# A change to a kernel

A Trainium2 kernel in raw Bass. Each change is traced through the code before it is run; then its result is given, and at the end why.

## The inputs

The reference program's inputs, by name, type and shape:

~~~text
L0_attn_x: float32 [2, 4096, 256]
L0_attn_norm_w: float32 [256]
L0_attn_in_proj_w: float32 [1024, 256]
L0_attn_conv_w: float32 [512, 1, 4]
L0_attn_conv_b: float32 [512]
L0_attn_x_proj_w: float32 [48, 512]
L0_attn_dt_proj_w: float32 [512, 16]
L0_attn_dt_proj_b: float32 [512]
L0_attn_A_log: float32 [512, 16]
L0_attn_D_param: float32 [512]
L0_attn_out_proj_w: float32 [256, 512]
L0_ffn_gate_w: float32 [8, 256]
L0_ffn_w1: float32 [8, 512, 256]
L0_ffn_w2: float32 [8, 256, 512]
L0_ffn_w3: float32 [8, 512, 256]
~~~

## The kernel

This version passes the check below. Parts that the changes do not touch are left out, as marked.

~~~python
from contextlib import ExitStack
import concourse.bass as bass
from concourse import mybir
F32 = mybir.dt.float32
ALU = mybir.AluOpType
ACT = mybir.ActivationFunctionType
AX = mybir.AxisListType
P = 128
LN_EPS = 1e-5
RMS_EPS = 1.1920928955078125e-07
JITTER2 = 0.02
def wait(eng, sem, value):
    if not isinstance(value, int) or value > 0:
        eng.wait_ge(sem, value)
def at_col(table, i):
    return table[:, i:i + 1] if isinstance(i, int) else table[:, bass.ds(i, 1)]
def build(nc, x, norm_w, inT_d, conv_w, conv_b, xpT_d, dtT_d, dt_b, A_log, D_par, outT_d, gwT_d, w1T_d, w2T_d, w3T_d, out):
    BATCH, SEQ, DM = x.shape
    DI = conv_w.shape[0]
    TAPS = conv_w.shape[2]
    NS = A_log.shape[1]
    R = dtT_d.shape[0]
    E = gwT_d.shape[1]
    HID = w1T_d.shape[2]
    T = 256
    NT = T // P
    KD = DM // P
    CH = DI // P
    IC = HID // P
    U = CH * NS // 2
    assert U == 32 and BATCH == 2 and NT == 2
    ROWS = R + 2 * NS
    HALO = TAPS - 1
    JB = JB_ = SEQ // T
    RING = 4
    TILES = BATCH * SEQ // P
    SLOTTED = TILES * 2 + E
    J0 = 3
    PER = 11
    NSTATS = TILES + 6
    W_STEP = J0 - 1
    NTILES = 2 * TILES + E - 1
    LAST = 2 * TILES + E - 1 - PER * (JB_ - 1 - J0)
    with ExitStack() as ctx:
        def sb(name, shape, dt=F32):
            return ctx.enter_context(nc.sbuf_tensor(name, shape, dt))
        def psum(name, shape, dt=F32):
            return ctx.enter_context(nc.psum_tensor(name, shape, dt))
        def sem(name):
            return ctx.enter_context(nc.semaphore(name))
        W = sb("W", [P, 3 * E * KD * HID])
        part = E * KD * HID
        w1 = W[:, 0:part].rearrange("p (e k i) -> p e k i", e=E, k=KD)
        w3 = W[:, part:2 * part].rearrange("p (e k i) -> p e k i", e=E, k=KD)
        w2 = W[:, 2 * part:3 * part].rearrange("p (e k h) -> p e k h", e=E, k=IC)
        gy = W[:, 0:8 * 2 * DM].rearrange("p (r w d) -> p r w d", r=8, w=2)
        mo = W[:, part:part + 4 * NT * DM].rearrange("p (r t d) -> p r t d", r=4, t=NT)
        xall = W[:, 0:2 * part].rearrange("p (t d) -> p t d", t=TILES)
        scratch = [W[:, 2 * part + i * 1024:2 * part + (i + 1) * 1024] for i in range(8)]
        inT = sb("inT", [P, KD, 2 * DI])
        outT = sb("outT", [P, CH, DM])
        xpT = sb("xpT", [P, CH, ROWS])
        dtT = sb("dtT", [R, DI])
        gwT = sb("gwT", [P, KD, E])
        nw = sb("nw", [P, KD])
        cw = sb("cw", [P, CH, TAPS])
        cb = sb("cb", [P, CH])
        dtb = sb("dtb", [P, CH])
        dpar = sb("dpar", [P, CH])
        hdpar = sb("hdpar", [P, CH])
        alog = sb("alog", [P, CH, NS])
        aexp = sb("aexp", [P, CH, NS])
        nega = sb("nega", [P, CH, NS])
        ident = sb("ident", [P, P])
        ones = sb("ones", [P, P])
        below = sb("below", [P, P])
        mhalf = sb("mhalf", [P, TILES])
        mean = sb("mean", [P, TILES])
        var = sb("var", [P, TILES])
        rstd = sb("rstd", [P, TILES])
        rs = sb("rs", [P, TILES])
        gate = sb("gate", [P, 2 * TILES])
        slot = sb("slot", [P, 2 * TILES], mybir.dt.uint32)
        small = sb("small", [P, 8, E])
        smalli = sb("smalli", [P, 2, E], mybir.dt.int32)
        eid = sb("eid", [P, SLOTTED], mybir.dt.int32)
        xraw = sb("xraw", [P, NT, DM])
        tmpA = sb("tmpA", [P, CH, T])
        tmpB = sb("tmpB", [P, CH, T])
        xr = tmpA[:, 0:2, :]
        xn = tmpB[:, 0:2, :]
        xrT = sb("xrT", [P, 2, KD, T])
        xs = sb("xs", [P, CH, HALO + T])
        halo = sb("halo", [P, 2, CH, HALO])
        u2 = sb("u2", [P, 2, CH, T])
        delta = sb("delta", [P, 2, CH, T])
        xdbc = sb("xdbc", [ROWS, T])
        dA = sb("dA", [P, 2, 2, T])
        bc = sb("bc", [P, 2, 2, 2, T])
        dbu = sb("dbu", [P, RING, 2, T])
        prod = sb("prod", [P, RING, 2, T])
        carry = sb("carry", [P, 2, CH, NS])
        skip = sb("skip", [P, 2, CH, T])
        oacc = sb("oacc", [P, 2, NT, DM])
        xt = sb("xt", [P, DM])
        xtT = sb("xtT", [P, KD, P])
        ha = sb("ha", [P, HID])
        haT = sb("haT", [P, IC, P])
        yo = sb("yo", [P, DM])
        zs = sb("zs", [P, CH, T])
        res = sb("res", [P, NT, DM])
        YS = psum("YS", [P, CH, T])
        G = psum("G", [P, 2, 2, HID])
        FA = psum("FA", [P, 2, T])
        FB = psum("FB", [P, 2, T])
        bc_dram = nc.dram_tensor("bc_dram", (2, 2, NS, T), F32).ap()
        xbuf = nc.dram_tensor("xbuf", (SLOTTED * P, DM), F32).ap()
        ybuf = nc.dram_tensor("ybuf", (NTILES * P, DM), F32).ap()
        mamba_dram = nc.dram_tensor("mamba_dram", (BATCH, SEQ, DM), F32).ap()
        (s_ld, s_par, s_prep, s_id, s_x, s_xn, s_oinit, s_tr, s_xT, s_xsmm, s_zmm, s_xs,
         s_halo, s_conv, s_tu, s_u, s_xpmm, s_xdbc, s_bcst, s_dtmm, s_abs, s_rel, s_et, s_ln,
         s_w1, s_sp, s_delta, s_du, s_skip, s_da, s_dbu, s_scan, s_carry, s_prod, s_sum, s_tz,
         s_z, s_ysum, s_y, s_omm, s_res, s_mamba, s_zsrc, s_zfill, s_stats, s_rstd, s_nrm, s_ptr,
         s_pev, s_plg, s_lg, s_nd, s_rexp, s_route, s_tot, s_cnt, s_slot, s_disp, s_w, s_xt,
         s_xtr, s_xtT, s_h1, s_h3, s_th, s_a2, s_ha, s_hatr, s_haT, s_y2, s_yo, s_yst,
         s_comb, s_iota, s_pair) = [sem(n) for n in """s_ld s_par s_prep s_id s_x s_xn s_oinit s_tr s_xT
            s_xsmm s_zmm s_xs s_halo s_conv s_tu s_u s_xpmm s_xdbc s_bcst s_dtmm s_abs s_rel s_et s_ln s_w1 s_sp
            s_delta s_du s_skip s_da s_dbu s_scan s_carry s_prod s_sum s_tz s_z
            s_ysum s_y s_omm s_res s_mamba
            s_zsrc s_zfill s_stats s_rstd s_nrm s_ptr s_pev s_plg s_lg s_nd s_rexp s_route s_tot s_cnt s_slot s_disp
            s_w s_xt s_xtr s_xtT s_h1 s_h3 s_th s_a2 s_ha s_hatr s_haT s_y2 s_yo s_yst s_comb s_iota s_pair""".split()]
        s_bc = [sem(f"s_bc{i}") for i in range(2)]
        s_xall = [sem(f"s_xall{i}") for i in range(8)]
# ... lines 134 to 138 left out
        bnst = scratch[2][:, 0:TILES * 6].rearrange("p (t k) -> p t k", k=6)
        pxT = W[:, 2 * part + 6 * 1024:2 * part + 7 * 1024].rearrange("p (k d t) -> p k d t", k=2, d=KD)
        LG = YS[:, 0:2, :].rearrange("p c t -> p (c t)").rearrange("p (t e) -> p t e", e=E)
        x_v = x.rearrange("b (j t p) d -> b j p t d", p=P, t=NT)
        mamba_v = mamba_dram.rearrange("b (j t p) d -> b j p t d", p=P, t=NT)
        out_v = out.rearrange("b (j t p) d -> b j p t d", p=P, t=NT)
        NPREP = KD + 5
        def number(j, b):
            return j * 2 + b
        def before(j, b, k=1):
            for _ in range(k):
                j, b = (j, 0) if b else (j - 1, 1)
                if isinstance(j, int) and j < 0:
                    return None
            return j, b
        def after(j, b):
            j, b = (j, 1) if b == 0 else (j + 1, 0)
            return None if isinstance(j, int) and j >= JB else (j, b)
        def lagged(j, b, v, lag, per=32):
            if v >= lag:
                return (j, b), v - lag
            blk = before(j, b)
            return blk and (blk, v - lag + per)
        def run(eng, step):
            for j in range(J0 + 1):
                step(j, 0)
                step(j, 1)
            with eng.Fori(J0 + 1, JB - 1) as j:
                step(j, 0)
                step(j, 1)
            step(JB - 1, 0)
            step(JB - 1, 1)
        def tiles_at(j, b, v, stage):
            known = isinstance(j, int)
            for k in range(PER):
                at = k * 2 * U // PER + stage
                if at == U * b + v and not (known and (j < J0 or j == JB - 1 and k >= LAST)):
                    return (j - J0) * PER + k, k
                if at - 2 * U == U * b + v and not (known and j <= J0):
                    return (j - J0 - 1) * PER + k, k
            return None
        SHIFT = 3
        SLOTS = {"gate_y": (3, 3), "normalise": (2, 2)}
        for name, v in (("out", 4), ("result", 7), ("transpose", 6), ("copy_xT", 7), ("xs", 9), ("copy_xs", 10),
                        ("conv", 11), ("tanh_u", 13), ("silu_u", 14), ("x_proj", 15), ("copy_xdbc", 16),
                        ("dt", 17), ("abs", 18), ("relu", 20), ("exp", 20), ("w_1", 21), ("softplus", 22),
                        ("delta", 25)):
            SLOTS[name] = (v, v + SHIFT)
        SLOTS |= {"z": (24, 26), "tanh_z": (26, 28), "silu_z": (27, 29)}
        PAIRED = (0, 2)
        XT, XT_COPY, H1, H3, TANH, A2, MULT, HT, HT_COPY, Y, YO = 0, 1, 2, 4, 4, 5, 6, 7, 8, 9, 10
        def bank_before(g, k):
            return g - (2 if k >= 2 else 1 + k if PER % 2 and k == 0 else 3 if PER % 2 else 2)
        def due(name, b, v, parts=1):
            k = v - SLOTS[name][b]
            return k + 1 if 0 <= k < parts else 0
        block = ctx.enter_context(nc.Block())
        @block.sync
        def _(sp):
            def load_x(j, b):
                n = number(j, b)
                wait(sp, s_xn, 4 * n)
                wait(sp, s_oinit, n)
                sp.dma_start(xraw[:, :, :], x_v[b, j]).then_inc(s_x, 16)
            def store_bc(j, b):
                n = number(j, b)
                sp.wait_ge(s_xdbc, n + 1)
                wait(sp, s_prod, 32 * (n - 1))
                sp.dma_start(bc_dram[b].rearrange("k s t -> (k s) t"), xdbc[R:ROWS, :]).then_inc(s_bcst, 16)
# ... lines 208 to 214 left out
            def store_out(j, b):
                sp.wait_ge(s_res, number(j, b) + 1)
                sp.dma_start(mamba_v[b, j], res[:, :, :]).then_inc(s_mamba, 16)
            def load_tile(g):
                wait(sp, s_xtr, g)
                src = xbuf.rearrange("(g p) d -> g p d", p=P)
                sp.dma_start(xt[:, :], src[g]).then_inc(s_xt, 16)
            def store_tile(g):
                sp.wait_ge(s_yo, g + 1)
                sp.dma_start(ybuf.rearrange("(g p) d -> g p d", p=P)[g], yo[:, :]).then_inc(s_yst, 16)
# ... lines 225 to 232 left out
            sp.dma_start(cw[:, :, :], conv_w.rearrange("(c p) o k -> p c (o k)", p=P)).then_inc(s_par, 16)
            sp.dma_start(alog[:, :, :], A_log.rearrange("(c p) s -> p c s", p=P)).then_inc(s_par, 16)
            sp.dma_start(gwT[:, :, :], gwT_d.rearrange("(k p) e -> p k e", p=P)).then_inc(s_par, 16)
            sp.dma_start(xpT[:, :, :], xpT_d.rearrange("(c p) r -> p c r", p=P)).then_inc(s_par, 16)
# ... lines 237 to 246 left out
            def step(j, b):
                nxt = after(j, b)
                prv = before(j, b)
                for v in range(32):
                    if v % 4 == 0 and v < 28:
                        load_bc(j, b, v // 4 + 1)
                    if v == 28 and nxt:
                        load_bc(*nxt, 0)
                    if due("transpose", b, v) and nxt and after(*nxt):
                        load_x(*after(*nxt))
                    if due("result", b, v - 1) and prv:
                        store_out(*prv)
                    if due("copy_xdbc", b, v - 1) and nxt:
                        store_bc(*nxt)
                    if isinstance(j, int) and j == W_STEP and b == 0 and v == 0:
                        sp.wait_ge(s_slot, 2)
                        sp.wait_ge(s_disp, 16 * 2 * TILES)
                        for e in range(E):
                            sp.dma_start(w1[:, e], w1T_d[e].rearrange("(k p) i -> p k i", p=P)).then_inc(s_w, 16)
                            sp.dma_start(w3[:, e], w3T_d[e].rearrange("(k p) i -> p k i", p=P)).then_inc(s_w, 16)
                            sp.dma_start(w2[:, e], w2T_d[e].rearrange("(k p) h -> p k h", p=P)).then_inc(s_w, 16)
                        load_tile(0)
                    if (at := tiles_at(j, b, v, XT + 1)) and not (isinstance(at[0], int) and at[0] == NTILES - 1):
                        load_tile(at[0] + 1)
                    if at := tiles_at(j, b, v, YO):
                        store_tile(at[0])
# ... lines 273 to 289 left out
        def _(pool):
            def rstd_chain():
                done = 0
                def link(ins):
                    nonlocal done
                    done += 1
                    ins.then_inc(s_rstd, 1)
                    pool.wait_ge(s_rstd, done)
                a, c = scratch[6][:, 0:TILES], scratch[6][:, TILES:2 * TILES]
                pool.wait_ge(s_stats, NSTATS)
                link(pool.tensor_scalar(a, var[:, :], LN_EPS, None, ALU.add))
                link(pool.tensor_tensor(rstd[:, :], a, mhalf[:, :], ALU.pow))
                link(pool.tensor_tensor(a, var[:, :], rstd[:, :], ALU.mult))
                link(pool.tensor_tensor(c, a, rstd[:, :], ALU.mult))
                link(pool.tensor_scalar(a, c, RMS_EPS, None, ALU.add))
                link(pool.tensor_tensor(c, a, mhalf[:, :], ALU.pow))
                link(pool.tensor_tensor(rs[:, :], rstd[:, :], c, ALU.mult))
            def dispatch(i):
                if i == 0:
                    pool.wait_ge(s_slot, 1)
                    pool.wait_ge(s_zfill, 16 * (SLOTTED // (RING * 2)))
                    pool.wait_ge(s_nrm, TILES)
                pool.indirect_dma_start(xbuf[:, :], bass.IndirectOffsetOnAxis(ap=slot[:, i:i + 1], axis=0),
                                        xall[:, i % TILES, :], None).then_inc(s_disp, 16)
            def gather(i):
                if i == 0:
# ... lines 316 to 319 left out
                for w in range(2):
                    q = w * TILES + i
                    pool.indirect_dma_start(gy[:, i % 8, w, :], None, ybuf[:, :],
                                            bass.IndirectOffsetOnAxis(ap=slot[:, q:q + 1], axis=0)
                                            ).then_inc(s_gat[i % 8], 16)
            def sum_init(j, b):
                n = number(j, b)
                pool.wait_ge(s_xn, 4 * n + 2)
                wait(pool, s_res, n - 1)
                pool.tensor_tensor(oacc[:, b], xraw[:, :, :], xn, ALU.add).then_inc(s_oinit, 1)
            def softplus_sum(j, b):
                n = number(j, b)
                pool.wait_ge(s_w1, n + 1)
                pool.wait_ge(s_ln, n + 1)
                pool.tensor_tensor(tmpB[:, :, :], tmpB[:, :, :], tmpA[:, :, :], ALU.subtract).then_inc(s_sp, 1)
                pool.wait_ge(s_sp, 2 * n + 1)
                pool.tensor_tensor(tmpA[:, :, :], tmpB[:, :, :], zs[:, :, :], ALU.add).then_inc(s_sp, 1)
            def make_dbu(blk, v):
                (j, b), (s, c) = blk, divmod(v, CH)
                n = number(j, b)
                if v == 0:
                    pool.wait_ge(s_du, n + 1)
                if c == 0:
                    pool.wait_ge(s_bc[s % 2], 16 * (4 * n + s // 2 + 1))
                wait(pool, s_prod, 32 * n + v + 1 - RING)
                wait(pool, s_carry, 32 * n + v + 1 - RING)
                pool.tensor_tensor(dbu[:, v % RING],
                                   u2[:, b, c, :].unsqueeze(1).to_broadcast([P, 2, T]),
                                   bc[:, s % 2, 0], ALU.mult).then_inc(s_dbu, 1)
            def add_pair(blk, v):
                (j, b), c = blk, v % CH
                if c not in PAIRED:
                    return
                pool.wait_ge(s_prod, 32 * number(j, b) + v + 1)
                pool.tensor_tensor(prod[:, v % RING, 0], prod[:, v % RING, 0], prod[:, v % RING, 1],
                                   ALU.add).then_inc(s_pair, 1)
            pool.memset(ident[:, :], 0.0).then_inc(s_id, 1)
            pool.wait_ge(s_id, 1)
            pool.affine_select(out=ident[:, :], in_=ident[:, :], compare_op=ALU.not_equal, fill=1.0, base=0,
                               pattern=[[-1, P]], channel_multiplier=1).then_inc(s_id, 1)
            pool.memset(ones[:, :], 1.0).then_inc(s_id, 1)
            pool.wait_ge(s_id, 3)
            pool.affine_select(out=below[:, :], in_=ones[:, :], compare_op=ALU.is_gt, fill=0.0, base=0,
                               pattern=[[1, P]], channel_multiplier=-1).then_inc(s_id, 1)
            pool.iota(eid[:, :], [[1, SLOTTED]], base=0, channel_multiplier=0).then_inc(s_iota, 1)
            pool.memset(mhalf[:, :], -0.5).then_inc(s_id, 1)
            pool.memset(halo[:, :, :, :], 0.0).then_inc(s_id, 1)
            pool.memset(carry[:, :, :, :], 0.0).then_inc(s_id, 1)
            pool.memset(prod[:, :, :, :], 0.0).then_inc(s_zsrc, 1)
            rstd_chain()
            sum_init(0, 0)
            softplus_sum(0, 0)
            make_dbu((0, 0), 0)
            make_dbu((0, 0), 1)
            def step(j, b):
                nxt = after(j, b)
                prv = before(j, b)
                for v in range(32):
                    if v < 30:
                        make_dbu((j, b), v + 2)
                    elif nxt:
                        make_dbu(nxt, v - 30)
                    if u := lagged(j, b, v, 2):
                        add_pair(*u)
                    i = 32 * number(j, b) + v
                    if isinstance(i, int) and i < 2 * TILES:
                        dispatch(i)
                    if due("result", b, v - 2) and nxt:
                        sum_init(*nxt)
                    if due("softplus", b, v) and nxt:
                        softplus_sum(*nxt)
            run(pool, step)
            add_pair((JB - 1, 1), 30)
            add_pair((JB - 1, 1), 31)
            for i in range(TILES):
                gather(i)
        @block.scalar
        def _(act):
            def dispatch_T(i, k):
                act.wait_ge(s_ptr, 2 * i + k + 1)
                wait(act, s_plg, 4 * (i - 1) + 4)
                act.copy(pxT[:, k], (FB if k else FA)[:, :, :]).then_inc(s_pev, 1)
            def evacuate_rT(j, b):
                n = number(j, b)
                act.wait_ge(s_tr, n + 1)
                wait(act, s_zmm, 2 * (n - 1))
                act.copy(xrT[:, b], FB[:, :, :]).then_inc(s_xT, 1)
            def logits():
                act.wait_ge(s_plg, TILES)
                act.copy(lg[:, :, :], LG).then_inc(s_lg, 1)
                act.activation(lgabs[:, :, :], LG, ACT.Abs).then_inc(s_lg, 1)
            def route_exp():
                act.wait_ge(s_nd, 1)
                act.activation(scratch[3], scratch[3], ACT.Exp, scale=-1.0).then_inc(s_rexp, 1)
            def tile_step(j, b, v):
                if at := tiles_at(j, b, v, XT_COPY):
                    g, k = at
                    act.wait_ge(s_xtr, g + 1)
                    wait(act, s_h3, g)
                    act.copy(xtT[:, :, :], FB[:, 0, :].rearrange("p (k t) -> p k t", k=KD)).then_inc(s_xtT, 1)
                if at := tiles_at(j, b, v, TANH):
                    g, k = at
                    act.wait_ge(s_h1, g + 1)
                    wait(act, s_hatr, g)
                    act.activation(ha[:, :], G[:, k % 2, 0, :], ACT.Tanh, scale=0.5).then_inc(s_th, 1)
                if at := tiles_at(j, b, v, HT_COPY):
                    g, k = at
                    act.wait_ge(s_hatr, g + 1)
                    wait(act, s_y2, g)
                    act.copy(haT[:, :, :], G[:, k % 2, 0, :].rearrange("p (k t) -> p k t", k=IC)).then_inc(s_haT, 1)
                if at := tiles_at(j, b, v, YO):
                    g, k = at
                    act.wait_ge(s_y2, g + 1)
                    wait(act, s_yst, 16 * g)
                    act.copy(yo[:, :], G[:, k % 2, 1, 0:DM]).then_inc(s_yo, 1)
            def halo_in(j, b):
                n = number(j, b)
                wait(act, s_conv, 16 * n)
                wait(act, s_halo, 2 * n)
                act.copy(xs[:, :, 0:HALO], halo[:, b]).then_inc(s_halo, 1)
            def halo_out(j, b):
                n = number(j, b)
                act.wait_ge(s_xs, 2 * n + 2)
                act.wait_ge(s_halo, 2 * n + 1)
                act.copy(halo[:, b], xs[:, :, T:T + HALO]).then_inc(s_halo, 1)
            def copy_xs(j, b, q):
# ... lines 446 to 448 left out
                wait(act, s_halo, 2 * n)
                src = FB if q else FA
                act.copy(xs[:, 2 * q:2 * q + 2, HALO:HALO + T], src[:, :, :]).then_inc(s_xs, 1)
            def tanh_u(j, b):
                n = number(j, b)
                act.wait_ge(s_conv, 16 * n + 16)
                act.wait_ge(s_oinit, n + 1)
                act.activation(tmpB[:, :, :], tmpA[:, :, :], ACT.Tanh, scale=0.5).then_inc(s_tu, 1)
            def skip_term(j, b):
                n = number(j, b)
                act.wait_ge(s_u, n + 1)
                wait(act, s_y, n - 1)
                for c in range(CH):
                    i = act.mul(skip[:, b, c, :], u2[:, b, c, :], hdpar[:, c:c + 1])
                i.then_inc(s_skip, 1)
            def copy_xdbc(j, b):
                n = number(j, b)
                act.wait_ge(s_xpmm, n + 1)
                wait(act, s_dtmm, 2 * n)
                wait(act, s_bcst, 16 * n)
                act.copy(xdbc[:, :], FA[0:ROWS, 0, :]).then_inc(s_xdbc, 1)
            def abs_dt(j, b, q):
                n = number(j, b)
                act.wait_ge(s_dtmm, 2 * n + q + 1)
                act.wait_ge(s_u, n + 1)
                src = FA if q else FB
                for k in range(2):
                    i = act.activation(tmpA[:, 2 * q + k, :], src[:, k, :], ACT.Abs,
                                       bias=dtb[:, 2 * q + k:2 * q + k + 1])
                i.then_inc(s_abs, 1)
            def exp_ln(j, b):
                n = number(j, b)
                act.wait_ge(s_abs, 2 * n + 2)
                act.activation(tmpB[:, :, :], tmpA[:, :, :], ACT.Exp, scale=-1.0).then_inc(s_et, 1)
                act.wait_ge(s_et, n + 1)
                wait(act, s_omm, NT * (n - 1))
                act.activation(zs[:, :, :], tmpB[:, :, :], ACT.Ln, bias=1.0).then_inc(s_ln, 1)
            def tanh_z(j, b, q):
                n = number(j, b)
                act.wait_ge(s_zmm, 2 * n + q + 1)
                if after(j, b):
                    act.wait_ge(s_sp, 2 * (n + 1) + 2)
                act.activation(tmpB[:, 2 * q:2 * q + 2, :], (FA if q else FB)[:, :, :], ACT.Tanh,
                               scale=0.5).then_inc(s_tz, 1)
            def make_da(blk, v):
                (j, b), (s, c) = blk, divmod(v, CH)
                n = number(j, b)
                if v == 0:
                    act.wait_ge(s_delta, n + 1)
                wait(act, s_scan, 32 * n + v - 1)
                for k in range(2):
                    i = act.activation(dA[:, v % 2, k, :], delta[:, b, c, :], ACT.Exp,
                                       scale=nega[:, c, 2 * s + k:2 * s + k + 1])
                i.then_inc(s_da, 1)
            def keep_carry(blk, v):
                (j, b), (s, c) = blk, divmod(v, CH)
                act.wait_ge(s_scan, 32 * number(j, b) + v + 1)
                act.copy(carry[:, b, c, 2 * s:2 * s + 2], dbu[:, v % RING, :, T - 1]).then_inc(s_carry, 1)
            act.wait_ge(s_par, 16 * 11)
            act.activation(aexp[:, :, :], alog[:, :, :], ACT.Exp).then_inc(s_prep, 1)
            for k in range(2):
                dispatch_T(0, k)
            with act.Fori(1, TILES // 4) as i:
                for k in range(2):
                    dispatch_T(i, k)
            logits()
            route_exp()
            evacuate_rT(0, 0)
            act.wait_ge(s_id, 7)
            halo_in(0, 0)
            copy_xs(0, 0, 0)
            copy_xs(0, 0, 1)
            halo_out(0, 0)
            tanh_u(0, 0)
            copy_xdbc(0, 0)
            act.wait_ge(s_prep, NPREP)
            skip_term(0, 0)
            abs_dt(0, 0, 0)
            abs_dt(0, 0, 1)
            exp_ln(0, 0)
            make_da((0, 0), 0)
            def step(j, b):
                nxt = after(j, b)
                for v in range(32):
                    if v < 31:
                        make_da((j, b), v + 1)
                    elif nxt:
                        make_da(nxt, 0)
                    if u := lagged(j, b, v, 1):
                        keep_carry(*u)
                    tile_step(j, b, v)
                    if nxt:
                        if due("copy_xT", b, v):
                            evacuate_rT(*nxt)
                        if due("copy_xs", b, v):
                            halo_in(*nxt)
                        if q := due("copy_xs", b, v, 2):
                            copy_xs(*nxt, q - 1)
                            if q == 2:
                                halo_out(*nxt)
                        if due("tanh_u", b, v):
                            tanh_u(*nxt)
                        if due("copy_xdbc", b, v):
                            copy_xdbc(*nxt)
                            skip_term(*nxt)
                        if q := due("abs", b, v, 2):
                            abs_dt(*nxt, q - 1)
                        if due("exp", b, v):
                            exp_ln(*nxt)
                    if q := due("tanh_z", b, v, 2):
                        tanh_z(j, b, q - 1)
            run(act, step)
            keep_carry((JB - 1, 1), 31)
        @block.vector
        def _(dve):
            def stats():
                done = 0
                def link(ins):
                    nonlocal done
                    done += 1
                    ins.then_inc(s_stats, 1)
                    dve.wait_ge(s_stats, TILES + done)
                for g in range(8):
                    dve.wait_ge(s_xall[g], 16 * 4)
                    for j in range(g // 2 * 4, g // 2 * 4 + 4):
                        for t in range(NT):
                            i = (2 * j + g % 2) * NT + t
                            dve.bn_stats(bnst[:, i, :], xall[:, i, :]).then_inc(s_stats, 1)
                dve.wait_ge(s_stats, TILES)
                a, c = scratch[7][:, 0:TILES], scratch[7][:, TILES:2 * TILES]
                link(dve.tensor_tensor(a, bnst[:, :, 1], bnst[:, :, 4], ALU.add))
                link(dve.tensor_scalar(mean[:, :], a, 0.5, None, ALU.mult))
                link(dve.tensor_tensor(a, bnst[:, :, 1], bnst[:, :, 4], ALU.subtract))
                link(dve.scalar_tensor_tensor(out=c, in0=a, scalar=0.25, in1=a, op0=ALU.mult, op1=ALU.mult))
                link(dve.tensor_tensor(a, bnst[:, :, 2], bnst[:, :, 5], ALU.add))
                link(dve.scalar_tensor_tensor(out=var[:, :], in0=a, scalar=1.0 / DM, in1=c, op0=ALU.mult, op1=ALU.add))
            def normalise_all(i):
                for t in range(4):
                    q = 4 * i + t
                    row = xall[:, q, :] if isinstance(q, int) else xall[:, bass.ds(q, 1), :].rearrange("p a d -> p (a d)")
                    dve.tensor_scalar(row, row, at_col(mean, q), at_col(rstd, q),
                                      ALU.subtract, ALU.mult).then_inc(s_nrm, 1)
            def normalise(j, b):
                n = number(j, b)
# ... lines 593 to 595 left out
                for dst, scale in ((xn, rstd), (xr, rs)):
                    for t in range(NT):
                        q = NT * n + t
                        dve.tensor_scalar(dst[:, t, :], xraw[:, t, :], at_col(mean, q), at_col(scale, q),
                                          ALU.subtract, ALU.mult).then_inc(s_xn, 1)
            done = 0
            def link(ins):
                nonlocal done
                done += 1
                ins.then_inc(s_route, 1)
                dve.wait_ge(s_route, done)
            def four(i):
                return scratch[i].rearrange("p (w t e) -> p w t e", w=2, e=E)
            def route():
# ... lines 610 to 623 left out
                link(dve.tensor_tensor(diff, vb, lgb, ALU.subtract))
                dve.tensor_scalar(scratch[3], scratch[2], 0.0, None, ALU.max).then_inc(s_nd, 1)
                link(dve.tensor_tensor(equal, lgb, vb, ALU.is_equal))
                link(dve.tensor_tensor(keep, abb, vb, ALU.max))
# ... lines 628 to 646 left out
            def place():
# ... lines 648 to 682 left out
                dve.wait_ge(s_slot, 1)
                dve.tensor_scalar(eid[:, :], scratch[3][:, 0:SLOTTED], float(E - 1), None, ALU.min).then_inc(s_slot, 1)
            def tile_a2(j, b, v):
                if at := tiles_at(j, b, v, A2):
                    g, k = at
                    dve.wait_ge(s_th, g + 1)
                    dve.scalar_tensor_tensor(out=ha[:, :], in0=ha[:, :], scalar=1.0, in1=G[:, k % 2, 0, :],
                                             op0=ALU.add, op1=ALU.mult).then_inc(s_a2, 1)
            def tile_ha(j, b, v):
                if at := tiles_at(j, b, v, MULT):
                    g, k = at
                    dve.wait_ge(s_h3, g + 1)
                    dve.wait_ge(s_a2, g + 1)
                    dve.tensor_tensor(ha[:, :], ha[:, :], G[:, k % 2, 1, :], ALU.mult).then_inc(s_ha, 1)
# ... lines 697 to 707 left out
            def conv(j, b, q):
# ... lines 709 to 713 left out
                for k in range(TAPS):
                    for c in (2 * q, 2 * q + 1):
                        src = xs[:, c, k:k + T]
                        if k == 0:
                            i = dve.tensor_scalar(tmpA[:, c, :], src, cw[:, c, 0:1], cb[:, c:c + 1], ALU.mult, ALU.add)
                        else:
                            dve.wait_ge(s_conv, 16 * n + 8 * q + 2 * (k - 1) + c % 2 + 1)
                            i = dve.scalar_tensor_tensor(out=tmpA[:, c, :], in0=src, scalar=cw[:, c, k:k + 1],
                                                         in1=tmpA[:, c, :], op0=ALU.mult, op1=ALU.add)
                        i.then_inc(s_conv, 1)
            def silu_u(j, b):
                n = number(j, b)
                dve.wait_ge(s_tu, n + 1)
                wait(dve, s_dbu, 32 * (n - 1))
                dve.scalar_tensor_tensor(out=u2[:, b], in0=tmpB[:, :, :], scalar=1.0, in1=tmpA[:, :, :],
                                         op0=ALU.add, op1=ALU.mult).then_inc(s_u, 1)
            def relu_dt(j, b, q):
                n = number(j, b)
                dve.wait_ge(s_abs, 2 * n + q + 1)
                wait(dve, s_da, 32 * (n - 1))
                src = FA if q else FB
                for k in range(2):
                    c = 2 * q + k
                    i = dve.tensor_scalar(delta[:, b, c, :], src[:, k, :], dtb[:, c:c + 1], 0.0, ALU.add, ALU.max)
                i.then_inc(s_rel, 1)
            def w_minus_1(j, b):
                n = number(j, b)
                dve.wait_ge(s_et, n + 1)
                dve.tensor_scalar(tmpA[:, :, :], tmpB[:, :, :], 1.0, -1.0, ALU.add, ALU.add).then_inc(s_w1, 1)
            def make_delta(j, b):
                n = number(j, b)
                dve.wait_ge(s_sp, 2 * n + 2)
                dve.wait_ge(s_rel, 2 * n + 2)
                dve.tensor_tensor(delta[:, b], delta[:, b], tmpA[:, :, :], ALU.add).then_inc(s_delta, 1)
                dve.wait_ge(s_delta, n + 1)
                dve.wait_ge(s_skip, n + 1)
                dve.wait_ge(s_xpmm, n + 1)
                dve.scalar_tensor_tensor(out=u2[:, b], in0=delta[:, b], scalar=0.5, in1=u2[:, b],
                                         op0=ALU.mult, op1=ALU.mult).then_inc(s_du, 1)
            def scan(j, b, v):
                s, c = divmod(v, CH)
                g = 32 * number(j, b) + v
                dve.wait_ge(s_da, g + 1)
                dve.wait_ge(s_dbu, g + 1)
                wait(dve, s_carry, g + 1 - 64)
                for k in range(2):
                    i = dve.tensor_tensor_scan(dbu[:, v % RING, k, :], dA[:, v % 2, k, :], dbu[:, v % RING, k, :],
                                               carry[:, b, c, 2 * s + k:2 * s + k + 1], ALU.mult, ALU.add)
                i.then_inc(s_scan, 1)
            def times_c(blk, v):
                (j, b), (s, c) = blk, divmod(v, CH)
                n = number(j, b)
                g = 32 * n + v
                dve.wait_ge(s_scan, g + 1)
                if c == 0:
                    dve.wait_ge(s_bc[s % 2], 16 * (4 * n + s // 2 + 1))
                if isinstance(g, int) and g == 0:
                    dve.wait_ge(s_zfill, 16 * (SLOTTED // (RING * 2)))
                wait(dve, s_sum, g + 1 - RING)
                dve.tensor_tensor(prod[:, v % RING], dbu[:, v % RING], bc[:, s % 2, 1], ALU.mult).then_inc(s_prod, 1)
            def silu_z(j, b, q):
                n = number(j, b)
                dve.wait_ge(s_tz, 2 * n + q + 1)
                dve.scalar_tensor_tensor(out=zs[:, 2 * q:2 * q + 2, :], in0=tmpB[:, 2 * q:2 * q + 2, :], scalar=1.0,
                                         in1=(FA if q else FB)[:, :, :], op0=ALU.add, op1=ALU.mult).then_inc(s_z, 1)
            def gate_y(j, b):
                n = number(j, b)
                dve.wait_ge(s_sum, 32 * (n + 1))
                for c in range(0, CH, 2):
                    i = dve.tensor_tensor(skip[:, b, c:c + 2, :], YS[:, c:c + 2, :], skip[:, b, c:c + 2, :], ALU.add)
                i.then_inc(s_ysum, 1)
                dve.wait_ge(s_ysum, n + 1)
                dve.wait_ge(s_z, 2 * n + 2)
                dve.tensor_tensor(zs[:, :, :], skip[:, b], zs[:, :, :], ALU.mult).then_inc(s_y, 1)
            def result(j, b):
                n = number(j, b)
                dve.wait_ge(s_omm, NT * (n + 1))
                dve.wait_ge(s_oinit, n + 1)
                wait(dve, s_mamba, 16 * n)
                dve.tensor_tensor(res[:, :, :], FA[:, :, :], oacc[:, b], ALU.add).then_inc(s_res, 1)
            dve.wait_ge(s_par, 16 * 11)
            for k in range(KD):
                dve.tensor_scalar(inT[:, k, :], inT[:, k, :], nw[:, k:k + 1], None, ALU.mult).then_inc(s_prep, 1)
            dve.tensor_scalar(xpT[:, :, :], xpT[:, :, :], 0.5, None, ALU.mult).then_inc(s_prep, 1)
            dve.tensor_scalar(outT[:, :, :], outT[:, :, :], 0.5, None, ALU.mult).then_inc(s_prep, 1)
            dve.tensor_scalar(hdpar[:, :], dpar[:, :], 0.5, None, ALU.mult).then_inc(s_prep, 1)
            dve.wait_ge(s_prep, 6)
            dve.tensor_scalar(nega[:, :, :], aexp[:, :, :], -1.0, None, ALU.mult).then_inc(s_prep, 1)
            dve.wait_ge(s_id, 7)
            stats()
            dve.wait_ge(s_rstd, 7)
            normalise(0, 0)
            normalise_all(0)
            with dve.Fori(1, TILES // 4) as i:
                normalise_all(i)
            route()
            place()
# ... lines 811 to 817 left out
            def step(j, b):
                nxt = after(j, b)
                prv = before(j, b)
                for v in range(32):
                    tile_a2(j, b, v)
                    scan(j, b, v)
                    if u := lagged(j, b, v, 1):
                        times_c(*u)
                    tile_ha(j, b, v)
                    if nxt:
                        if due("normalise", b, v):
                            normalise(*nxt)
                        if q := due("conv", b, v, 2):
                            conv(*nxt, q - 1)
                        if due("silu_u", b, v):
                            silu_u(*nxt)
                        if q := due("relu", b, v, 2):
                            relu_dt(*nxt, q - 1)
                        if due("w_1", b, v):
                            w_minus_1(*nxt)
                        if due("delta", b, v):
                            make_delta(*nxt)
                    if prv:
                        if due("gate_y", b, v):
                            gate_y(*prv)
                        if due("result", b, v):
                            result(*prv)
                    if q := due("silu_z", b, v, 2):
                        silu_z(j, b, q - 1)
# ... lines 847 to 854 left out
        def _(pe):
# ... lines 856 to 864 left out
            def dispatch_T(i):
                pe.wait_ge(s_nrm, 4 * i + 4)
                for k in range(2):
                    wait(pe, s_pev, 2 * (i - 1) + k + 1)
                    for t in range(2):
                        q = 4 * i + 2 * k + t
                        for d in range(KD):
                            o = pe.transpose((FB if k else FA)[:, d, t * P:(t + 1) * P],
                                             xall[:, q, d * P:(d + 1) * P], ident[:, :])
                    o.then_inc(s_ptr, 1)
# ... lines 875 to 891 left out
            def xs_mm(j, b, q):
                n = number(j, b)
                pe.wait_ge(s_xT, n + 1)
                if q == 0:
                    wait(pe, s_res, n - 1)
                else:
                    fb_free()
                in_proj(j, b, q, 0).then_inc(s_xsmm, 1)
# ... lines 900 to 915 left out
            def dt_mm(j, b, q):
# ... lines 917 to 921 left out
                for k in range(2):
                    c = 2 * q + k
                    i = pe.matmul((FA if q else FB)[:, k, :], dtT[:, c * P:(c + 1) * P], xdbc[0:R, :],
                                  start=True, stop=True)
                i.then_inc(s_dtmm, 1)
            def fb_free():
                if tile[0] is not None:
                    wait(pe, s_xtT, tile[0] + 1)
            def sum_states(blk, v):
                (j, b), (s, c) = blk, divmod(v, CH)
                n = number(j, b)
                paired = c in PAIRED
                if paired:
                    pe.wait_ge(s_pair, len(PAIRED) * (8 * n + s) + PAIRED.index(c) + 1)
                else:
                    pe.wait_ge(s_prod, 32 * n + v + 1)
                if v == 0:
                    wait(pe, s_ysum, n)
                for k in range(1 if paired else 2):
                    i = pe.matmul(YS[:, c, :], ident[:, :], prod[:, v % RING, k, :],
                                  start=(s == 0 and k == 0 and c % 2 == 0), stop=(s == NS // 2 - 1 and (paired or k == 1)),
                                  skip_group_check=True)
                i.then_inc(s_sum, 1)
            tile = [None]
            def expert_of(g):
                col = eid[0:1, g:g + 1] if isinstance(g, int) else eid[0:1, bass.ds(g, 1)]
                return pe.value_load(col, min_val=0, max_val=E - 1)
            def tile_step(j, b, v):
                if at := tiles_at(j, b, v, XT):
                    g, k = at
                    pe.wait_ge(s_xt, 16 * (g + 1))
                    wait(pe, s_xtT, g)
                    fb_last_front(j, b, v)
                    for c in range(KD):
                        i = pe.transpose(FB[:, 0, c * P:(c + 1) * P], xt[:, c * P:(c + 1) * P], ident[:, :])
                    i.then_inc(s_xtr, 1)
                    tile[0] = g
                if at := tiles_at(j, b, v, H1):
                    g, k = at
                    if isinstance(g, int) and g == 0:
                        pe.wait_ge(s_w, 16 * 3 * E)
                        pe.wait_ge(s_slot, 2)
                    e = expert_of(g)
                    pe.wait_ge(s_xtT, g + 1)
                    wait(pe, s_haT, bank_before(g, k) + 1)
                    for c in range(KD):
                        i = pe.matmul(G[:, k % 2, 0, :], xtT[:, c, :], w1[:, bass.ds(e, 1), c, :].rearrange("p a i -> p (a i)"),
                                      start=(c == 0), stop=(c == KD - 1))
                    i.then_inc(s_h1, 1)
                if at := tiles_at(j, b, v, H3):
                    g, k = at
                    e = expert_of(g)
                    wait(pe, s_yo, bank_before(g, k) + 1)
                    for c in range(KD):
                        i = pe.matmul(G[:, k % 2, 1, :], xtT[:, c, :], w3[:, bass.ds(e, 1), c, :].rearrange("p a i -> p (a i)"),
                                      start=(c == 0), stop=(c == KD - 1))
                    i.then_inc(s_h3, 1)
                if at := tiles_at(j, b, v, HT):
                    g, k = at
                    pe.wait_ge(s_ha, g + 1)
                    for c in range(IC):
                        i = pe.transpose(G[:, k % 2, 0, c * P:(c + 1) * P], ha[:, c * P:(c + 1) * P], ident[:, :])
                    i.then_inc(s_hatr, 1)
                if at := tiles_at(j, b, v, Y):
                    g, k = at
                    e = expert_of(g)
                    pe.wait_ge(s_haT, g + 1)
                    for c in range(IC):
                        i = pe.matmul(G[:, k % 2, 1, 0:DM], haT[:, c, :], w2[:, bass.ds(e, 1), c, :].rearrange("p a h -> p (a h)"),
                                      start=(c == 0), stop=(c == IC - 1))
                    i.then_inc(s_y2, 1)
# ... lines 993 to 1023 left out
            pe.matmul(FA[:, 0, 0:E], below[:, :], small[:, 1, :], start=True, stop=True)
            pe.matmul(FA[:, 0, E:2 * E], ones[:, :], small[:, 1, :], start=True, stop=True).then_inc(s_cnt, 1)
            pe.wait_ge(s_slot, 1)
            pe.wait_ge(s_prep, NPREP)
            xs_mm(0, 0, 0)
            xs_mm(0, 0, 1)
# ... lines 1030 to 1032 left out
            def step(j, b):
                nxt = after(j, b)
                prv = before(j, b)
                if b == 0:
                    tile[0] = (j - J0) * PER - 1 if not isinstance(j, int) or j > J0 else None
                for v in range(32):
                    if u := lagged(j, b, v, 3):
                        sum_states(*u)
                    tile_step(j, b, v)
                    if prv and (t := due("out", b, v, NT)):
                        out_mm(*prv, t - 1)
                    if nxt:
                        if due("transpose", b, v):
                            transpose_x(*nxt)
                        if q := due("xs", b, v, 2):
                            xs_mm(*nxt, q - 1)
                        if due("x_proj", b, v):
                            xproj_mm(*nxt)
                        if due("dt", b, v):
                            dt_mm(*nxt, 0)
                            dt_mm(*nxt, 1)
                    if q := due("z", b, v, 2):
                        z_mm(j, b, q - 1)
# ... lines 1056 to 1061 left out
def kernel(**inputs):
# ... lines 1063 to 1066 left out
    def a(name):
        return _np.asarray(inputs[name])
    def per_partition(name):
        return a(name).reshape(-1, P).T
# ... lines 1071 to 1080 left out
    for name, v in given.items():
        v = _np.ascontiguousarray(v)
        arrays[f"in_{name}_dram"] = v
        args.append(nc.dram_tensor(f"in_{name}_dram", v.shape, _mybir.dt.from_np(v.dtype), kind="ExternalInput").ap())
    shape = given["x"].shape
    args.append(nc.dram_tensor("out_0_dram", shape, _mybir.dt.float32, kind="ExternalOutput").ap())
# ... lines 1087 to 1090 left out
~~~

## The check

Each version is built for the chip and then run in the instruction-level simulator with its race detector on. The run must end, and the outputs must be finite and agree with the reference within bounds. A version can fail by a data race, a semaphore race, a deadlock, NaN or inf, wrong values, a read of memory that it has not written, or a refusal by the build. The simulator fills memory that was never written with NaN and refuses most reads of bytes that still belong to an earlier tile. The race detector takes semaphore waits and drains, with what follows from them, as order. Queue order serves between TensorE's matmuls and transposes, except in the row-tile case below; on another engine it does not order a compute instruction's write after an earlier compute instruction's read, whatever the distance. It also counts as data races, when nothing orders them, two engines on one PSUM bank and 32-partition quadrant, reads included; two matmuls from different row tiles of one tiling mode into one bank and quadrant; and two Pool instructions in which different Q7 cores both read or both write the same 16 partitions, the cores being counted from each operand's start partition. A wait on an engine's compute instruction covers its earlier compute instructions. Most reads of SBUF or PSUM bytes last written under another tensor's name are refused, padding included.

## Change 1, to the kernel above

~~~diff
--- before.py
+++ after.py
@@ -69,11 +69,8 @@
         dpar = sb("dpar", [P, CH])
         hdpar = sb("hdpar", [P, CH])
         alog = sb("alog", [P, CH, NS])
-        aexp = sb("aexp", [P, CH, NS])
-        nega = sb("nega", [P, CH, NS])
+        nega = alog
         ident = sb("ident", [P, P])
-        ones = sb("ones", [P, P])
-        below = sb("below", [P, P])
         mhalf = sb("mhalf", [P, TILES])
         mean = sb("mean", [P, TILES])
         var = sb("var", [P, TILES])
@@ -95,7 +92,7 @@
         u2 = sb("u2", [P, 2, CH, T])
         delta = sb("delta", [P, 2, CH, T])
         xdbc = sb("xdbc", [ROWS, T])
-        dA = sb("dA", [P, 2, 2, T])
+        dA = sb("dA", [P, RING, 2, T])
         bc = sb("bc", [P, 2, 2, 2, T])
         dbu = sb("dbu", [P, RING, 2, T])
         prod = sb("prod", [P, RING, 2, T])
@@ -104,6 +101,8 @@
         oacc = sb("oacc", [P, 2, NT, DM])
         xt = sb("xt", [P, DM])
         xtT = sb("xtT", [P, KD, P])
+        ones = xtT[:, 0, :]
+        below = xtT[:, 1, :]
         ha = sb("ha", [P, HID])
         haT = sb("haT", [P, IC, P])
         yo = sb("yo", [P, DM])
@@ -182,10 +181,13 @@
         for name, v in (("out", 4), ("result", 7), ("transpose", 6), ("copy_xT", 7), ("xs", 9), ("copy_xs", 10),
                         ("conv", 11), ("tanh_u", 13), ("silu_u", 14), ("x_proj", 15), ("copy_xdbc", 16),
                         ("dt", 17), ("abs", 18), ("relu", 20), ("exp", 20), ("w_1", 21), ("softplus", 22),
-                        ("delta", 25)):
+                        ("skip", 23), ("delta", 26)):
             SLOTS[name] = (v, v + SHIFT)
         SLOTS |= {"z": (24, 26), "tanh_z": (26, 28), "silu_z": (27, 29)}
         PAIRED = (0, 2)
+        PAIR_FROM = 4
+        def paired_at(j, b, c):
+            return c in PAIRED and not (isinstance(j, int) and number(j, b) < PAIR_FROM)
         XT, XT_COPY, H1, H3, TANH, A2, MULT, HT, HT_COPY, Y, YO = 0, 1, 2, 4, 4, 5, 6, 7, 8, 9, 10
         def bank_before(g, k):
             return g - (2 if k >= 2 else 1 + k if PER % 2 and k == 0 else 3 if PER % 2 else 2)
@@ -327,13 +329,15 @@
                 pool.wait_ge(s_xn, 4 * n + 2)
                 wait(pool, s_res, n - 1)
                 pool.tensor_tensor(oacc[:, b], xraw[:, :, :], xn, ALU.add).then_inc(s_oinit, 1)
-            def softplus_sum(j, b):
-                n = number(j, b)
-                pool.wait_ge(s_w1, n + 1)
+            def softplus_sum(j, b, part):
+                n = number(j, b)
+                if part == 1:
+                    pool.wait_ge(s_w1, n + 1)
+                    pool.tensor_tensor(tmpA[:, :, :], tmpB[:, :, :], tmpA[:, :, :], ALU.subtract).then_inc(s_sp, 1)
+                    return
                 pool.wait_ge(s_ln, n + 1)
-                pool.tensor_tensor(tmpB[:, :, :], tmpB[:, :, :], tmpA[:, :, :], ALU.subtract).then_inc(s_sp, 1)
                 pool.wait_ge(s_sp, 2 * n + 1)
-                pool.tensor_tensor(tmpA[:, :, :], tmpB[:, :, :], zs[:, :, :], ALU.add).then_inc(s_sp, 1)
+                pool.tensor_tensor(tmpA[:, :, :], tmpA[:, :, :], zs[:, :, :], ALU.add).then_inc(s_sp, 1)
             def make_dbu(blk, v):
                 (j, b), (s, c) = blk, divmod(v, CH)
                 n = number(j, b)
@@ -348,7 +352,7 @@
                                    bc[:, s % 2, 0], ALU.mult).then_inc(s_dbu, 1)
             def add_pair(blk, v):
                 (j, b), c = blk, v % CH
-                if c not in PAIRED:
+                if not paired_at(j, b, c):
                     return
                 pool.wait_ge(s_prod, 32 * number(j, b) + v + 1)
                 pool.tensor_tensor(prod[:, v % RING, 0], prod[:, v % RING, 0], prod[:, v % RING, 1],
@@ -368,7 +372,8 @@
             pool.memset(prod[:, :, :, :], 0.0).then_inc(s_zsrc, 1)
             rstd_chain()
             sum_init(0, 0)
-            softplus_sum(0, 0)
+            softplus_sum(0, 0, 1)
+            softplus_sum(0, 0, 2)
             make_dbu((0, 0), 0)
             make_dbu((0, 0), 1)
             def step(j, b):
@@ -386,8 +391,8 @@
                         dispatch(i)
                     if due("result", b, v - 2) and nxt:
                         sum_init(*nxt)
-                    if due("softplus", b, v) and nxt:
-                        softplus_sum(*nxt)
+                    if (due("softplus", b, v) or due("softplus", b, v - 2)) and nxt:
+                        softplus_sum(*nxt, 1 if due("softplus", b, v) else 2)
             run(pool, step)
             add_pair((JB - 1, 1), 30)
             add_pair((JB - 1, 1), 31)
@@ -476,10 +481,12 @@
                     i = act.activation(tmpA[:, 2 * q + k, :], src[:, k, :], ACT.Abs,
                                        bias=dtb[:, 2 * q + k:2 * q + k + 1])
                 i.then_inc(s_abs, 1)
-            def exp_ln(j, b):
+            def exp_dt(j, b):
                 n = number(j, b)
                 act.wait_ge(s_abs, 2 * n + 2)
                 act.activation(tmpB[:, :, :], tmpA[:, :, :], ACT.Exp, scale=-1.0).then_inc(s_et, 1)
+            def ln_dt(j, b):
+                n = number(j, b)
                 act.wait_ge(s_et, n + 1)
                 wait(act, s_omm, NT * (n - 1))
                 act.activation(zs[:, :, :], tmpB[:, :, :], ACT.Ln, bias=1.0).then_inc(s_ln, 1)
@@ -495,9 +502,9 @@
                 n = number(j, b)
                 if v == 0:
                     act.wait_ge(s_delta, n + 1)
-                wait(act, s_scan, 32 * n + v - 1)
+                wait(act, s_scan, 32 * n + v + 1 - RING)
                 for k in range(2):
-                    i = act.activation(dA[:, v % 2, k, :], delta[:, b, c, :], ACT.Exp,
+                    i = act.activation(dA[:, v % RING, k, :], delta[:, b, c, :], ACT.Exp,
                                        scale=nega[:, c, 2 * s + k:2 * s + k + 1])
                 i.then_inc(s_da, 1)
             def keep_carry(blk, v):
@@ -505,7 +512,7 @@
                 act.wait_ge(s_scan, 32 * number(j, b) + v + 1)
                 act.copy(carry[:, b, c, 2 * s:2 * s + 2], dbu[:, v % RING, :, T - 1]).then_inc(s_carry, 1)
             act.wait_ge(s_par, 16 * 11)
-            act.activation(aexp[:, :, :], alog[:, :, :], ACT.Exp).then_inc(s_prep, 1)
+            act.activation(nega[:, :, :], alog[:, :, :], ACT.Exp).then_inc(s_prep, 1)
             for k in range(2):
                 dispatch_T(0, k)
             with act.Fori(1, TILES // 4) as i:
@@ -525,15 +532,17 @@
             skip_term(0, 0)
             abs_dt(0, 0, 0)
             abs_dt(0, 0, 1)
-            exp_ln(0, 0)
+            exp_dt(0, 0)
+            ln_dt(0, 0)
             make_da((0, 0), 0)
+            make_da((0, 0), 1)
             def step(j, b):
                 nxt = after(j, b)
                 for v in range(32):
-                    if v < 31:
-                        make_da((j, b), v + 1)
+                    if v < 30:
+                        make_da((j, b), v + 2)
                     elif nxt:
-                        make_da(nxt, 0)
+                        make_da(nxt, v - 30)
                     if u := lagged(j, b, v, 1):
                         keep_carry(*u)
                     tile_step(j, b, v)
@@ -550,11 +559,14 @@
                             tanh_u(*nxt)
                         if due("copy_xdbc", b, v):
                             copy_xdbc(*nxt)
-                            skip_term(*nxt)
                         if q := due("abs", b, v, 2):
                             abs_dt(*nxt, q - 1)
                         if due("exp", b, v):
-                            exp_ln(*nxt)
+                            exp_dt(*nxt)
+                        if due("exp", b, v - 1):
+                            ln_dt(*nxt)
+                        if due("skip", b, v):
+                            skip_term(*nxt)
                     if q := due("tanh_z", b, v, 2):
                         tanh_z(j, b, q - 1)
             run(act, step)
@@ -757,7 +769,7 @@
                 dve.wait_ge(s_dbu, g + 1)
                 wait(dve, s_carry, g + 1 - 64)
                 for k in range(2):
-                    i = dve.tensor_tensor_scan(dbu[:, v % RING, k, :], dA[:, v % 2, k, :], dbu[:, v % RING, k, :],
+                    i = dve.tensor_tensor_scan(dbu[:, v % RING, k, :], dA[:, v % RING, k, :], dbu[:, v % RING, k, :],
                                                carry[:, b, c, 2 * s + k:2 * s + k + 1], ALU.mult, ALU.add)
                 i.then_inc(s_scan, 1)
             def times_c(blk, v):
@@ -798,7 +810,7 @@
             dve.tensor_scalar(outT[:, :, :], outT[:, :, :], 0.5, None, ALU.mult).then_inc(s_prep, 1)
             dve.tensor_scalar(hdpar[:, :], dpar[:, :], 0.5, None, ALU.mult).then_inc(s_prep, 1)
             dve.wait_ge(s_prep, 6)
-            dve.tensor_scalar(nega[:, :, :], aexp[:, :, :], -1.0, None, ALU.mult).then_inc(s_prep, 1)
+            dve.tensor_scalar(nega[:, :, :], nega[:, :, :], -1.0, None, ALU.mult).then_inc(s_prep, 1)
             dve.wait_ge(s_id, 7)
             stats()
             dve.wait_ge(s_rstd, 7)
@@ -930,9 +942,9 @@
             def sum_states(blk, v):
                 (j, b), (s, c) = blk, divmod(v, CH)
                 n = number(j, b)
-                paired = c in PAIRED
+                paired = paired_at(j, b, c)
                 if paired:
-                    pe.wait_ge(s_pair, len(PAIRED) * (8 * n + s) + PAIRED.index(c) + 1)
+                    pe.wait_ge(s_pair, len(PAIRED) * (NS // 2 * (n - PAIR_FROM) + s) + PAIRED.index(c) + 1)
                 else:
                     pe.wait_ge(s_prod, 32 * n + v + 1)
                 if v == 0:
~~~

### Trace

1. Hunks in order.
 - `nega = alog`; `aexp`, `ones`, `below` removed as tensors.
 - `dA` goes from 2 to RING = 4 slots.
 - `ones`, `below` become `xtT[:, 0, :]`, `xtT[:, 1, :]`.
 - SLOTS gains "skip" (23, 26); "delta" moves from 25 to 26, so (26, 29).
 - `PAIR_FROM = 4` and `paired_at`: blocks 0 to 3 skip the Pool pre-add (`s_pair`, `prod`, YS).
 - `softplus_sum` splits into two parts two v apart and works in `tmpA` only (`s_sp`).
 - `exp_ln` splits into `exp_dt` and `ln_dt` (`s_et`, `s_ln`).
 - `make_da` runs two steps ahead, with a new `s_scan` wait.
 - The Exp and the times -1 run in place on `nega`.
 - `skip_term` moves from the copy_xdbc slot to its own.
 - `scan` reads `dA[:, v % RING]`.
 - `sum_states` counts `s_pair` from block 4.

2. Shapes. U == 32 = CH*NS//2. The views fix the rest: CH 4, NS 16, T 256, DM 256, KD 2, HID 512, E 8, TILES 64, and part = 8192 so that the eight scratch pieces fit. R is inferred as 16, so ROWS is 48; TAPS is inferred as 4.

3. Space. Does the larger `dA` fit? It grows by 4096 B; the four removed tensors free 256+256+512+512 = 1536 B. Per-partition bytes:
 - W 98304; inT 8192; outT 4096; xpT 768; dtT 2048; gwT 64; nw, cw, cb, dtb, dpar, hdpar 136; alog 256; ident 512: 114376.
 - Five [P, 64] tables 1280; gate, slot 1024; small 256; smalli 64; eid 544: 117544.
 - xraw 2048; tmpA, tmpB 8192; xrT 4096; xs 4144; halo 96; u2, delta 16384; xdbc 1024: 153528.
 - dA, bc, dbu, prod 32768; carry 512; skip 8192; oacc 4096: 199096.
 - xt, xtT 2048; ha, haT 4096; yo 1024; zs 4096; res 2048: 212408.

 The Trainium skill's SBUF page gives about 208 KiB usable, so about 400 B remain. Rounding each tensor to 32 B adds about 104 B. Lines 134 to 138 are left out; a real allocation there would overflow. The names they define that appear elsewhere (`s_gat`, `lg`, `lgabs`) could be semaphores and scratch views. The sum fits, narrowly, with that unseen place remaining.

4. `nega` in place. The DMA writes `alog`, ACT waits `s_par` 176 and writes Exp over it. DVE's `wait_ge(s_prep, 6)`: the increments before it are one Exp, KD = 2 for inT, then xpT, outT and hdpar, total 6, so all must have landed, the Exp included. The seventh is the negation, and NPREP = 7. ACT waits NPREP before `make_da`. The value is -exp(A_log), as before. Elementwise in place on one tensor name: no unwritten read.

5. `ones` and `below` in `xtT`. Pool writes both, with s_id 3 waited before `below` is made. Could ACT's first `act.copy(xtT...)` race PE's `below`/`ones` matmuls? That copy waits `s_xtr` 1, posted by a PE transpose issued after those matmuls. The Trainium skill's TensorE page states that matmuls start and complete in program order, and a wait covers earlier instructions. Pool's writes and its read of `ones` are covered by ACT's `wait_ge(s_id, 7)`. The shape is [128,128] in both halves, and the underlying name is still xtT. Whether route or place, left out, read them otherwise cannot be seen; tiles start at j = 3, after all of that.

6. `dA` ring. Slot v%4 was last read by scan v-4. `s_scan` counts one per v, so the need is 32n+v-3, and the wait is `32 * n + v + 1 - RING`, identical. The prologue issues v = 0 and 1; step v issues v+2; at v = 30 and 31 it issues nxt 0 and 1. 32 % 4 = 0, so slots agree across blocks. `scan` waits `s_da` g+1. The reuse of `delta[b]` two blocks on is guarded by `wait(dve, s_da, 32 * (n - 1))`.

7. Does the longer lead deadlock? ACT at v = 30 waits `s_delta` for nxt, issued by DVE at v = 26 or 29. DVE reaches 29 needing da 29 (ACT v = 27) and dbu 29 (Pool v = 27, which needs carry 26, kept by ACT at v = 26). `make_delta` for b = 1 at DVE 29 needs `s_sp` from Pool 27 and `s_skip` from ACT 26. For b = 0: DVE 26, Pool 24, ACT 23. Each waits on an earlier or already issuable step. DVE scan 30 and 31 need da issued at ACT 28 and 29. No cycle.

8. `exp_dt` at 20/23, `ln_dt` at 21/24, `w_minus_1` at DVE 21/24 after `s_et`. Part 1 at Pool 22/25 waits `s_w1`, which carries `s_et`, and writes tmpA = tmpB - tmpA. ACT's Exp has read the old tmpA by then. Ln and part 1 only read tmpB, so they may overlap. Part 2 waits `s_ln` and `s_sp` 2n+1 and adds zs: (et - w) + ln, the former sum in another buffer. `s_sp` still rises twice per block, part 1 before part 2.

9. Who next writes tmpB? `tanh_z` at 26/28 waits `s_sp` 2(n+1)+2, posted at Pool 24/27; part 2 waited `s_ln`, so ACT's Ln read and part 1's read are both finished. In the first block, `normalise` of the next block comes after `make_delta(0,0)`, whose wait on `s_sp` carries the same facts; normalise's own waits are partly left out. zs is rewritten by `silu_z` only after `s_tz`, hence after part 2. tmpA's last reader, `make_delta`, is followed by `dve.wait_ge(s_delta, n + 1)` on the same engine. Closed.

10. `skip_term`, moved. It reads u2 after `s_u`; `make_delta` overwrites u2 only after `s_skip`. It writes skip[b] after `s_y` n-1, so gate_y of block n-2 is done. gate_y of block n runs later on DVE, which waited `s_skip`. Nothing between the old and new slots reads skip[b] for that block.

11. Pairing. For n = 0 to 3 (all static j) `add_pair` returns and PE waits `s_prod` 32n+v+1, then issues both k. Does k = 1 accumulate? `start` holds only for k == 0, s == 0, even c. That clears the bank's bits, the first matmul sets c's columns, k = 1 adds, and the odd c first overwrites on clear bits, as the Trainium skill's PSUM page states. `stop` falls on k == 1.

12. The `s_pair` count: block 4, s = 0, c = 0 waits 2*(8*0+0)+0+1 = 1, the first increment. Last of block 4: 2*7+1+1 = 16; block 5 starts at 17. In the Fori, j >= 4 gives n >= 8, and the lagged (j-1, 1) is symbolic with n = 7, both paired in Pool and PE alike. The final block, n = 31, ends in `add_pair(..., 30)`, matching the wait 2*(8*27+7)+2 = 448 = 16*28. `prod` reuse stays behind `wait(dve, s_sum, g + 1 - RING)`: in unpaired blocks PE is the only reader, in paired ones PE waited for Pool.

13. Weighing. No printed line leads to a race, a hang or an altered value. The riskiest new access is ACT's write of `xtT` over `ones`/`below`, closed by `act.wait_ge(s_xtr, g + 1)` and PE program order. The largest remaining doubt is the roughly 400 B of SBUF margin with five declaration lines unseen. A pass is expected.

Verdict before the run: it passes the check (chance of passing: 85 in 100).

### Result

The version passed the check.

## Why change 1 passed

A near version failed with a data race:

~~~text
RaceCondition: Single-core race (core 0)
WRITE(tmpB) without proper synchronization with prior op READ(tmpB) which is Activation instruction #53, but this WRITE is only synchronized with Activation instructions through #52.
Prior Instruction I-3589 : ACT Activation wait:S[s_et]>=1 out=[dt.float32@zs_set:[[1024, 128], [1, 1024]]] in=[dt.float32@tmpB_set:[[1024, 128], [1, 1024]], 1, 1, 0] func=ActivationFunctionType.Ln  update:S[s_ln]++1
Current Instruction I-871 :  PL TensorTensor wait:S[s_w1]>=1 out=[dt.float32@tmpB_set:[[1024, 128], [1, 1024]]] in=[dt.float32@tmpB_set:[[1024, 128], [1, 1024]], dt.float32@tmpA_set:[[1024, 128], [1, 1024]]] op=AluOpType.subtract  update:S[s_sp]++1
~~~

From that version to this one:

~~~diff
--- before.py
+++ after.py
@@ -334,9 +334,9 @@
                 if part == 1:
                     pool.wait_ge(s_w1, n + 1)
-                    pool.tensor_tensor(tmpB[:, :, :], tmpB[:, :, :], tmpA[:, :, :], ALU.subtract).then_inc(s_sp, 1)
+                    pool.tensor_tensor(tmpA[:, :, :], tmpB[:, :, :], tmpA[:, :, :], ALU.subtract).then_inc(s_sp, 1)
                     return
                 pool.wait_ge(s_ln, n + 1)
                 pool.wait_ge(s_sp, 2 * n + 1)
-                pool.tensor_tensor(tmpA[:, :, :], tmpB[:, :, :], zs[:, :, :], ALU.add).then_inc(s_sp, 1)
+                pool.tensor_tensor(tmpA[:, :, :], tmpA[:, :, :], zs[:, :, :], ALU.add).then_inc(s_sp, 1)
             def make_dbu(blk, v):
                 (j, b), (s, c) = blk, divmod(v, CH)
~~~

The delicate place is part 1 of `softplus_sum`. The change moves it ahead of `s_ln`: it waits only `pool.wait_ge(s_w1, n + 1)`. That wait reaches back through DVE's `w_minus_1` to its `s_et`, so it covers ACT's Exp but not the Ln, which waits for the same `s_et` and reads `tmpB` into `zs`.

The near version wrote part 1's result into `tmpB`. The message names that pair: the write I-871 waits `S[s_w1]>=1` and is synchronised with Activation instructions only through #52, while the Ln, I-3589, is #53.

The passing version writes `tmpA[:, :, :], tmpB[:, :, :], tmpA[:, :, :]`. Now Ln and part 1 both only read `tmpB`. `tmpA` is free: its writer `w_minus_1` posts `s_w1`, and Exp's earlier read of it is covered by `s_et`. Part 2 waits `s_ln` and `s_sp` at 2n+1 before adding `zs` into `tmpA`. The next `tmpB` writer in the steady steps, `tanh_z`, waits `s_sp` 2(n+1)+2, so Ln has finished.

In the kernel before the change the write to `tmpB` was protected by `pool.wait_ge(s_ln, n + 1)`, which stood ahead of it. The deciding rule, that a write needs a wait covering the earlier read on another engine, comes from the message and the stated check. The simulator pass leaves the chip not run.

The trace in hindsight. Step 8 decided it: "Ln and part 1 only read tmpB, so they may overlap" is exactly what the near version broke. Step 9 supplied the later `tmpB` writer. Recounted and right: 212408 bytes in step 3, six `s_prep` increments before the negation in step 4, and 448 in step 12.

Step 13 named `xtT` as the riskiest access; the near run points to `tmpB`, which step 8 had already closed. Step 3 left lines 134 to 138 open, step 5 route and place, and step 9 normalise's waits. The pass settles for this check that the build found space and that no reported race came from those lines.

To carry over. When one wait is split off so that an in-place step can start earlier, check which readers the dropped wait covered; if one still reads the buffer, either keep a wait that covers it ahead of the write or let the result go to a buffer whose accesses the remaining wait does cover.
